# Transformer layer with self-attention, cross-attention and a routed mixture-of-experts feed-forward

A Trainium2 kernel in raw Bass, and a series of changes to it. Each change is traced through the code, then its result is given.

Each of the five engines runs its own instruction stream inside one `nc.Block()`, and named semaphores are the only ordering between them. A loop over `B` batches normalizes rows, runs banded self-attention and cross-attention with operands split into high and low parts, and records the routing choices. A loop over four blocks of `NB` = 512 rows then computes the shared expert, and a loop over eight groups of `EU` = 4 experts gathers rows, runs the expert matmuls and scatters with accumulate. Most working tiles are slices of one SBUF `arena` that different phases reuse, and the PSUM tiles such as `pv` and `duo` are shared between matmul results and their readers. `hold` waits for a loop-dependent count through a register, and `const_ready` marks the end of the setup.

## The inputs

The reference program's inputs, by name, type and shape:

~~~text
x: float32 [8, 256, 512]
ctx_512: float32 [8, 256, 128]
L0_attn_Wq: float32 [512, 512]
L0_attn_Wkv: float32 [512, 256]
L0_attn_Wo: float32 [512, 512]
L0_attn_bo: float32 [512]
L0_ffn_gate_w: float32 [32, 512]
L0_ffn_gate_bias: float32 [32]
L0_ffn_w1: float32 [32, 512, 256]
L0_ffn_w2: float32 [32, 256, 512]
L0_ffn_w3: float32 [32, 512, 256]
L0_ffn_shared_gate: float32 [512, 512]
L0_ffn_shared_up: float32 [512, 512]
L0_ffn_shared_down: float32 [512, 512]
~~~

## The kernel

This version passes the check below. Parts that the changes do not touch are left out, as marked.

~~~python
import numpy as np
import concourse.bass as bass
from concourse import mybir
from contextlib import ExitStack
F32 = mybir.dt.float32
F32R = mybir.dt.float32r
BF16 = mybir.dt.bfloat16
U32 = mybir.dt.uint32
ALU = mybir.AluOpType
ACT = mybir.ActivationFunctionType
AX = mybir.AxisListType
P = 128
B, S, D = 8, 256, 512
N = B * S
NT = N // P
DC = D // P
H, KVH, HD = 16, 4, 32
REP = H // KVH
GLOB, HALF = 64, 64
SQ = S - GLOB
XH, XKV, XD = 32, 8, 16
XREP = XH // XKV
NE, TOPK, F, CAP = 32, 4, 256, 128
GRP = 4
EPG = NE // GRP
EPS = 1e-5
NEG = -1e30
SPLIT_ROWS = 3 * HD
ALIBI_ROWS = 4
SHIFT_ROWS = 2
XSPLIT_ROWS = 6 * XD
EU = 4
NB = 512
ABSENT = 65535
TANH_HALF = 0.5
def _round_bits(a, bits):
    a = np.asarray(a, np.float64)
    m, e = np.frexp(a)
    return np.ldexp(np.rint(m * 2.0 ** bits) / 2.0 ** bits, e).astype(np.float32)
def constants():
    p = np.arange(P)
    upper = np.where(p[None, :] > p[:, None], 0.0, NEG).astype(np.float32)
    masks = np.stack([np.tile(upper, (1, 4)), np.tile(upper.T, (1, 4))], 1)
# ... lines 44 to 58 left out
    iota = np.tile(np.arange(NE, dtype=np.float32), (P, 1))
    small = np.concatenate([np.tile(first, (P, 1)), iota], 1)
# ... lines 61 to 65 left out
def build(nc, x, ctx, wq, wkv, wo, bo, gw, gb, w1, w2, w3, sg, su, sd,
          c_masks, c_mats, c_qrows, c_krows, c_small, c_token, c_slots, out):
    st = ExitStack()
    def sb(name, shape, dt=F32):
        return st.enter_context(nc.sbuf_tensor(name, shape, dt))
    def ps(name, cols):
        return st.enter_context(nc.psum_tensor(name, [P, cols], F32))
    def sem(name):
        return st.enter_context(nc.semaphore(name))
    def dram(name, shape, dt=F32):
        return nc.dram_tensor(name, shape, dt, kind="Internal").ap()
    with st:
# ... lines 78 to 103 left out
        ARENA = 27 * 1024
        arena = sb("arena", [P, ARENA])
        top = [0]
        def place(cols, shape=None, dt=F32):
            a = arena[:, top[0]:top[0] + cols]
            top[0] += cols
            assert top[0] <= ARENA, top[0]
            if dt is not F32:
                a = a.bitcast(dt)
            return a
# ... lines 114 to 175 left out
        ht_sh = place(DC * NB).rearrange("p (c n) -> p c n", c=DC)
        th_sh, ga_sh = place(NB), place(NB)
        top[0] -= DC * NB + 2 * NB
        xgt = [place(D).rearrange("p (c n) -> p c n", c=DC) for r in range(2)]
        th_e = [place(F) for r in range(2)]
# ... lines 181 to 184 left out
        top[0] = ring_at
        big_oh = place(NT * TOPK * NE).rearrange("p (t k e) -> p t k e", t=NT, k=TOPK)
        big_pr = place(NT * TOPK * NE).rearrange("p (t k e) -> p t k e", t=NT, k=TOPK)
        cum = [place(NT * NE) for _ in range(2)]
        pos = place(NT * NE)
        posk, drop, slot, tot, wgt = (place(NT * TOPK) for _ in range(5))
        slot_u = place(NT * TOPK, dt=U32)
        top[0] = attention_top
        xg = [place(D) for _ in range(2)]
# ... lines 194 to 200 left out
        pv = [po[:, 0:512], po[:, 512:1024]]
        names = """const_in const_moved const_ready clear x_in w_in ffn_in ctx_in
            ln_stats ln_rstd xn1 abs_sum diag x_t xt_ready cw_t cwb_ready k_t k_split v_t v_ready q_t q_split
            bo_added kd_out ks_in qd_out qs_in s_unit s_max m_t m_rows shift_in st_unit e_ready pv_done at_ready
            wo_done x1 xn2 c_t c_hi c_rem c_mid c_split vx_ready kxd_out kxs_in n_t n_hi n_rem n_mid n_split
# ... lines 206 to 212 left out
        wg_in = [sem(f"wg_in{r}") for r in range(EU)]
        xg_in = [sem(f"xg_in{r}") for r in range(2)]
        y_out = sem("y_out")
        block = st.enter_context(nc.Block())
        def tile(b, t, n=1):
            return res[:, bass.ds(b * (2 * D) + t * D, n * D)]
        wait_register = {}
        def hold(engine, semaphore, count):
            if engine.engine not in wait_register:
                wait_register[engine.engine] = engine.alloc_register("wait_count")
            engine.reg_mov(wait_register[engine.engine], count)
            engine.wait_ge(s["const_ready"], 1)
            engine.wait_ge(semaphore, wait_register[engine.engine])
        @block.sync
        def _(sp):
            def go(dst, src, signal):
                sp.dma_start(dst, src).then_inc(s[signal], 16)
            go(res[:, :].rearrange("p (t d) -> p t d", t=NT), x.rearrange("b (u p) d -> p (b u) d", p=P), "x_in")
            go(xn[:, 0:2 * P], c_mats, "const_in")
            go(xr[:, 0:1024].rearrange("p (a n) -> p a n", a=2), c_masks, "const_in")
            go(small[:], c_small, "const_in")
            go(token[:], c_token, "const_in")
            go(gb_s[:], gb.rearrange("(o n) -> o n", o=1).broadcast_to([P, NE]), "const_in")
            go(bo_s[:], bo.rearrange("(o n) -> o n", o=1).broadcast_to([P, D]), "const_in")
            go(arena[96:102, ex_at:ex_at + 2 * KVH * P].rearrange("p (a h n) -> p a h n", a=2, h=KVH), c_krows,
               "const_in")
            go(arena[96:100, 0:H * SQ].rearrange("p (h n) -> p h n", h=H), c_qrows, "const_in")
            sp.wait_ge(s["const_moved"], 1)
            for dst, src in ((wq_s, wq), (wkv_s, wkv), (wo_s, wo), (gw_s[:], gw)):
                go(dst, src.rearrange("(c p) n -> p c n", p=P), "w_in")
            go(sd_s, sd.rearrange("(c p) n -> p c n", p=P), "ffn_in")
            go(slot_table, c_slots, "init_out")
            with sp.Fori(0, B) as b:
                hold(sp, s["c_split"], b)
                hold(sp, s["vx_ready"], b)
                go(ctx_s.rearrange("p (t n) -> p t n", t=2),
                   ctx[bass.ds(b, 1)].rearrange("o (t p) n -> p (o t) n", p=P), "ctx_in")
                hold(sp, s["k_split"], b + 1)
                go(kd[0], kh.bitcast(F32), "kd_out")
                go(kd[1], kl.bitcast(F32), "kd_out")
                hold(sp, s["kd_out"], b * 32 + 32)
                for n, part in enumerate((0, 1, 0)):
                    for blk, j0 in enumerate((P, GLOB)):
                        go(ks[n * HD:n * HD + HD, blk].bitcast(F32),
                           kd[part].rearrange("(g d) t -> d g t", d=HD)[:, :, j0:j0 + P], "ks_in")
                hold(sp, s["q_split"], b + 1)
                go(qd[0].rearrange("(c p) t -> p c t", p=P), qh.bitcast(F32), "qd_out")
                go(qd[1].rearrange("(c p) t -> p c t", p=P), ql.bitcast(F32), "qd_out")
                hold(sp, s["qd_out"], b * 32 + 32)
                for n, part in enumerate((0, 0, 1)):
                    go(qs[n * HD:n * HD + HD].bitcast(F32), qd[part].rearrange("(h d) t -> d h t", d=HD), "qs_in")
                hold(sp, s["c_split"], b + 1)
                for n in range(3):
                    go(kxd[n], kp[n], "kxd_out")
                hold(sp, s["kxd_out"], b * 48 + 48)
                for n, part in enumerate((0, 1, 0, 1, 2, 0)):
                    go(kxs[n * XD:n * XD + XD], kxd[part].rearrange("(g d) t -> d g t", d=XD), "kxs_in")
                hold(sp, s["m_rows"], b + 1)
                go(qs[100:101].bitcast(F32), nmh[:].bitcast(F32), "shift_in")
                go(qs[101:102].bitcast(F32), nml[:].bitcast(F32), "shift_in")
                hold(sp, s["n_split"], b + 1)
                for n in range(3):
                    go(qxd[n].rearrange("(c p) t -> p c t", p=P), xp[n].rearrange("p (c t) -> p c t", c=DC),
                       "qxd_out")
                hold(sp, s["qxd_out"], b * 48 + 48)
                for n, part in enumerate((0, 0, 1, 1, 0, 2)):
                    go(qxs[n * XD:n * XD + XD], qxd[part].rearrange("(h d) t -> d h t", d=XD), "qxs_in")
                hold(sp, s["x_rows"], b + 1)
                go(qxs[96:97], nxh[:], "xshift_in")
                go(qxs[97:98], nxl[:], "xshift_in")
                hold(sp, s["xn3"], b + 1)
                go(xnd[bass.ds(b * S, S)].rearrange("(t p) d -> p t d", p=P), xn.rearrange("p (t d) -> p t d", t=2),
                   "xnd_out")
            sp.wait_ge(s["wo_done"], B)
            for dst, src in ((sg_s, sg), (su_s, su)):
                go(dst, src.rearrange("(c p) n -> p c n", p=P), "ffn_in")
            with sp.Fori(0, N // NB) as n:
                hold(sp, s["res_final"], n * 4 + 4)
                go(out.rearrange("b (u p) d -> p (b u) d", p=P)[:, bass.ds(n * 4, 4)],
                   res[:, bass.ds(n * 4 * D, 4 * D)].rearrange("p (t d) -> p t d", t=4), "base_out")
            sp.wait_ge(s["sc_out"], NT * TOPK * 16)
            with sp.Fori(0, NE // EU) as i:
                for r in range(EU):
                    hold(sp, s["down_done"], i * EU)
                    e = i * EU + r
                    sp.dma_start(iw[r][:], slot_table[bass.ds(e * CAP, CAP)]).then_inc(iw_in[r], 16)
                    w13 = h13[r].rearrange("p c (a f) -> p c a f", a=2)
                    sp.dma_start(w13[:, :, 0], w1[bass.ds(e, 1)].rearrange("o (p c) f -> p (o c) f", c=DC)
                                 ).then_inc(wg_in[r], 16)
                    sp.dma_start(w13[:, :, 1], w3[bass.ds(e, 1)].rearrange("o (p c) f -> p (o c) f", c=DC)
                                 ).then_inc(wg_in[r], 16)
                    sp.dma_start(h2[r], w2[bass.ds(e, 1)].rearrange("o (p c) d -> p (o c) d", c=2)
                                 ).then_inc(wg_in[r], 16)
                hold(sp, y_out, i * (EU * 16) + EU * 16)
            sp.wait_ge(s["base_out"], N // NB * 16)
            sp.wait_ge(s["xnd_out"], B * 16)
        @block.gpsimd
        def _(pool):
            def norm_scale(count):
                pool.wait_ge(s["ln_stats"], count)
                nc.gpsimd.tensor_tensor(rstd[:], mv[:, :, 1], power[:], ALU.pow).then_inc(s["ln_rstd"], 1)
            pool.wait_ge(s["x_in"], 16)
            nc.gpsimd.memset(ones[:], 1.0)
            nc.gpsimd.memset(onesb[:], 1.0)
            nc.gpsimd.memset(vx, 1.0)
            for r in range(2):
                op = nc.gpsimd.memset(xg[r], 0.0)
            op.then_inc(s["clear"], 1)
            pool.wait_ge(s["clear"], 1)
            nc.gpsimd.memset(kxs[96:98], 1.0).then_inc(s["clear"], 1)
            pool.wait_ge(s["clear"], 2)
            pool.wait_ge(s["const_moved"], 1)
            nc.gpsimd.memset(power[:], -0.5).then_inc(s["const_ready"], 1)
            with pool.Fori(0, B) as b:
                norm_scale(b * 3 + 1)
                pool.wait_ge(s["xn1"], b + 1)
                for t in range(2):
                    op = nc.gpsimd.tensor_tensor(tile(b, t), tile(b, t), bo_s[:], ALU.add)
                op.then_inc(s["bo_added"], 1)
                norm_scale(b * 3 + 2)
                norm_scale(b * 3 + 3)
            pool.wait_ge(s["slot_ready"], 1)
            pool.wait_ge(s["init_out"], 16)
            with pool.Fori(0, NT) as t:
                pool.wait_ge(s["sc_out"], t * (TOPK * 16))
                nc.gpsimd.tensor_copy(si[:], slot_u[:, bass.ds(t * TOPK, TOPK)])
                nc.gpsimd.tensor_copy(sdat[:, :, 0], token[:, bass.ds(t, 1)].broadcast_to([P, TOPK]))
                nc.gpsimd.tensor_copy(sdat[:, :, 1].bitcast(F32), wgt[:, bass.ds(t * TOPK, TOPK)]
                                      ).then_inc(s["si_ready"], 1)
                hold(pool, s["si_ready"], t + 1)
                for k in range(TOPK):
                    nc.gpsimd.indirect_dma_start(
                        slot_table, bass.IndirectOffsetOnAxis(ap=si[:, k:k + 1], axis=0), sdat[:, k, :], None,
                        bounds_check=NE * CAP - 1, oob_is_err=False).then_inc(s["sc_out"], 16)
            pool.wait_ge(s["base_out"], N // NB * 16)
            pool.wait_ge(s["xnd_out"], B * 16)
            flat = out.rearrange("b s d -> (b s) d")
            def gather(i, r):
                hold(pool, iw_in[r], i * 16 + 16)
                if r < 2:
                    hold(pool, s["xe_t"], i * EU)
                else:
                    hold(pool, s["xe_t"], i * EU + r - 1)
                nc.gpsimd.indirect_dma_start(xg[r % 2], None, xnd, bass.IndirectOffsetOnAxis(ap=iw[r][:, 0:1], axis=0),
                                             bounds_check=N - 1, oob_is_err=False).then_inc(xg_in[r % 2], 16)
            with pool.Fori(0, NE // EU) as i:
                gather(i, 0)
                gather(i, 1)
                for r in range(EU):
                    if r + 2 < EU:
                        gather(i, r + 2)
                    hold(pool, s["y_ready"], i * EU + r + 1)
                    hold(pool, y_out, i * (EU * 16) + r * 16)
                    nc.gpsimd.indirect_dma_start(flat, bass.IndirectOffsetOnAxis(ap=iw[r][:, 0:1], axis=0), ye[r % 2],
                                                 None, bounds_check=N - 1, oob_is_err=False,
                                                 compute_op=ALU.add).then_inc(y_out, 16)
                hold(pool, y_out, i * (EU * 16) + EU * 16)
        @block.scalar
        def _(act):
            def copy(dst, src, signal, func=ACT.Copy, **kw):
                nc.scalar.activation(dst, src, func, **kw).then_inc(s[signal], 1)
            act.wait_ge(s["const_in"], 8 * 16)
            nc.scalar.activation(ident[:], xn[:, 0:P], ACT.Copy)
            nc.scalar.activation(identb[:], xn[:, 0:P], ACT.Copy)
            nc.scalar.activation(trib[:], xn[:, P:2 * P], ACT.Copy)
            nc.scalar.activation(masks[:], xr[:, 0:1024].rearrange("p (a n) -> p a n", a=2), ACT.Copy)
            nc.scalar.activation(ks[96:102], arena[96:102, ex_at:ex_at + 2 * KVH * P].rearrange(
                "p (a h n) -> p a h n", a=2, h=KVH), ACT.Copy)
            nc.scalar.activation(qs[96:100], arena[96:100, 0:H * SQ].rearrange("p (h n) -> p h n", h=H), ACT.Copy
                                 ).then_inc(s["const_moved"], 1)
            with act.Fori(0, B) as b:
                act.wait_ge(s["xn1"], b + 1)
                for t in range(2):
                    copy(junk, xn[:, t * D:t * D + D], "abs_sum", ACT.Abs, accum_out=asum[:, t:t + 1])
                    act.wait_ge(s["abs_sum"], b * 3 + t + 1)
                copy(asum[:], asum[:], "abs_sum", ACT.Exp, scale=-1.0)
                act.wait_ge(s["x_t"], b + 1)
                copy(xt, pt[:].rearrange("p (c n) -> p c n", c=DC), "xt_ready")
                act.wait_ge(s["cw_t"], b + 1)
                copy(cwb, pv[0][:, 0:S], "cwb_ready", scale=float(HD) ** -0.5)
                act.wait_ge(s["v_t"], b + 1)
                copy(vs, pb[:, 0:3 * P].rearrange("p (s n) -> p s n", s=3), "v_ready")
                act.wait_ge(s["ctx_in"], b * 16 + 16)
                copy(vx[:, :, :, 0:XD], ctx_s.rearrange("p (t h c) -> p t h c", t=2, h=XKV), "vx_ready")
                act.wait_ge(s["c_t"], b + 1)
                copy(kp[0], pv[1][:, 0:S], "c_hi")
                act.wait_ge(s["c_rem"], b + 1)
                copy(kp[1], kr, "c_mid")
                for u in range(8):
                    act.wait_ge(s["st_unit"], b * 8 + u + 1)
                    if u >= 4:
                        act.wait_ge(s["pv_done"], b * 4 + (u - 4) // 2 + 1)
                    copy(e4[u % 4], quad[u % 4], "e_ready", ACT.Exp)
                act.wait_ge(s["n_t"], b + 1)
                copy(xp[0], pt[:], "n_hi")
                act.wait_ge(s["n_rem"], b + 1)
                copy(xp[1], xr, "n_mid")
                for u in range(16):
                    act.wait_ge(s["xst_unit"], b * 16 + u + 1)
                    if u >= 3:
                        act.wait_ge(s["xpv_done"], b * 16 + u - 2)
                    copy(ex[u % 3], duo[u % 2][:], "xe_ready", ACT.Exp, scale=float(XD) ** -0.5)
                    if u % 4 == 1 and u > 4:
                        pair = u // 4 - 1
                        act.wait_ge(s["xpv_done"], b * 16 + pair * 4 + 4)
                        copy(ox[:, pair * 512:pair * 512 + 512], pv[pair % 2], "ox_ready")
                act.wait_ge(s["xpv_done"], b * 16 + 16)
                copy(ox[:, 3 * 512:4 * 512], pv[1], "ox_ready")
                act.wait_ge(s["t3_t"], b + 1)
                copy(xt3[:, :, bass.ds(b * S, S)], pt[:].rearrange("p (c n) -> p c n", c=DC), "xt3_ready")
                act.wait_ge(s["g_mm"], b + 1)
                copy(gl[:], pv[0][0:NE, 0:S], "gl_ready")
                act.wait_ge(s["g_t"], b + 1)
                act.wait_ge(s["sc_read"], b)
                copy(sc[:], pv[1][:, 0:2 * NE].rearrange("p (t e) -> p t e", t=2), "th_ready", ACT.Tanh, scale=0.5)
            with act.Fori(0, N // NB) as n:
                for m in range(DC):
                    act.wait_ge(s["sh_gu"], n * DC + m + 1)
                    act.wait_ge(s["sh_h"], n * DC + m)
                    copy(th_sh, duo[m % 2][:, 0:NB], "sh_th", ACT.Tanh, scale=0.5)
            with act.Fori(0, NE // EU) as i:
                for r in range(EU + 1):
                    if r < EU:
                        act.wait_ge(s["xe_t"], i * EU + r + 1)
                        if r >= 2:
                            act.wait_ge(s["up_done"], i * EU + r - 1)
                        copy(xgt[r % 2], pt[:, r % 2 * 512:r % 2 * 512 + 512].rearrange("p (c n) -> p c n", c=DC),
                             "xe_tr")
                    if r > 0:
                        q = r - 1
                        act.wait_ge(s["up_done"], i * EU + q + 1)
                        if q >= 2:
                            act.wait_ge(s["h_done"], i * EU + q - 1)
                        copy(th_e[q % 2], quad[q % 2][:, 0:F], "th_done", ACT.Tanh, scale=0.5)
                        act.wait_ge(s["ht_t"], i * EU + q + 1)
                        if q >= 2:
                            act.wait_ge(s["down_done"], i * EU + q - 1)
                        copy(hte[q % 2], pv[q % 2][:, 0:2 * P].rearrange("p (c n) -> p c n", c=2), "ht_ready")
        @block.vector
        def _(dve):
            v = nc.vector
            chain = {"base": 0, "n": 0}
            def link(ins):
                chain["n"] += 1
                ins.then_inc(s["dve"], 1)
                hold(dve, s["dve"], chain["base"] + chain["n"])
            def norm(b, count, signal):
                for t in range(2):
                    link(v.bn_stats(bnst[:, t, :], tile(b, t)))
                for t in range(2):
                    op = v.bn_aggr(mv[:, t, :], bnst[:, t, :])
                link(op)
                v.tensor_scalar(mv[:, :, 1], mv[:, :, 1], EPS, None, ALU.add).then_inc(s["ln_stats"], 1)
                dve.wait_ge(s["ln_rstd"], count)
                dve.wait_ge(s["ln_stats"], count)
                for t in range(2):
                    op = v.tensor_scalar(xn[:, t * D:t * D + D], tile(b, t), mv[:, t, 0:1], rstd[:, t:t + 1],
                                         ALU.subtract, ALU.mult)
                op.then_inc(s[signal], 1)
            dve.wait_ge(s["x_in"], 16)
            dve.wait_ge(s["const_ready"], 1)
            STEPS = 48
            with dve.Fori(0, B) as b:
                chain["base"], chain["n"] = b * STEPS, 0
                hold(dve, s["t3_t"], b)
                hold(dve, s["xnd_out"], b * 16)
                norm(b, b * 3 + 1, "xn1")
                dve.wait_ge(s["abs_sum"], b * 3 + 3)
                link(v.tensor_scalar(asum[:], asum[:], 1.0, None, ALU.add))
                link(v.reciprocal(asum[:], asum[:]))
                for t in range(2):
                    op = v.tensor_scalar(dg[:, t * P:t * P + P], ident[:], asum[:, t:t + 1], None, ALU.mult)
                op.then_inc(s["diag"], 1)
                dve.wait_ge(s["k_t"], b + 1)
# ... lines 487 to 489 left out
                dve.wait_ge(s["q_t"], b + 1)
                dve.wait_ge(s["cwb_ready"], b + 1)
                dve.wait_ge(s["xo_t"], b * 2)
                link(v.tensor_tensor(qf, pa[:].rearrange("p (c n) -> p c n", c=DC)[:, :, 0:SQ],
# ... lines 494 to 573 left out
                link(v.tensor_tensor(oh[:], iota.unsqueeze(1).unsqueeze(1).broadcast_to([P, 2, TOPK, NE]),
                                     idf[:].unsqueeze(3).broadcast_to([P, 2, TOPK, NE]), ALU.is_equal))
                with nc.allow_low_precision(reason="each sum is 0 or 1"):
                    v.reduce_sum(mall[:, bass.ds(b * 2 * NE, 2 * NE)], oh[:].rearrange("p t k e -> p t e k"), AX.X)
                v.tensor_tensor(ohs[:], oh[:], sc[:].unsqueeze(2).broadcast_to([P, 2, TOPK, NE]), ALU.mult
# ... lines 579 to 586 left out
            for n, d in enumerate((1, 2, 4, 8)):
                a, c = cum[n % 2], cum[(n + 1) % 2]
                v.tensor_copy(c[:, 0:d * NE], a[:, 0:d * NE])
                link(v.tensor_tensor(c[:, d * NE:], a[:, d * NE:], a[:, 0:(NT - d) * NE], ALU.add))
            link(v.tensor_copy(pos[:, 0:NE], pv[0][:, 0:NE]))
            link(v.tensor_tensor(pos[:, NE:], pv[0][:, NE:], cum[0][:, 0:(NT - 1) * NE], ALU.add))
            idv = idall[:].rearrange("p (t k) -> p t k", t=NT)
            link(v.tensor_tensor(big_oh, iota.unsqueeze(1).unsqueeze(1).broadcast_to([P, NT, TOPK, NE]),
                                 idv.unsqueeze(3).broadcast_to([P, NT, TOPK, NE]), ALU.is_equal))
            link(v.tensor_tensor(big_pr, big_oh, pos.rearrange("p (t e) -> p t e", t=NT).unsqueeze(2).broadcast_to(
                [P, NT, TOPK, NE]), ALU.mult))
            link(v.reduce_sum(posk, big_pr.rearrange("p t k e -> p (t k) e"), AX.X))
            link(v.tensor_scalar(drop, posk, CAP - 0.5, 1e6, ALU.is_gt, ALU.mult))
            link(v.scalar_tensor_tensor(slot, idall[:], float(CAP), posk, ALU.mult, ALU.add))
            link(v.tensor_tensor(slot, slot, drop, ALU.add))
            link(v.tensor_copy(slot_u, slot))
            scv = scall[:].rearrange("p (t k) -> p t k", t=NT)
            link(v.reduce_sum(tot[:, 0:NT], scv, AX.X))
            link(v.tensor_scalar(tot[:, 0:NT], tot[:, 0:NT], 1e-20, None, ALU.add))
            link(v.reciprocal(tot[:, 0:NT], tot[:, 0:NT]))
            v.scalar_tensor_tensor(wgt.rearrange("p (t k) -> p t k", t=NT), scv, 2.0,
                                   tot[:, 0:NT].unsqueeze(2).broadcast_to([P, NT, TOPK]), ALU.mult, ALU.mult
                                   ).then_inc(s["slot_ready"], 1)
            with dve.Fori(0, N // NB) as n:
                for m in range(DC):
                    dve.wait_ge(s["sh_th"], n * DC + m + 1)
                    dve.wait_ge(s["sh_down"], n * 4)
                    chain2 = v.scalar_tensor_tensor(ga_sh, th_sh, 1.0, duo[m % 2][:, 0:NB], ALU.add, ALU.mult)
                    chain2.then_inc(s["route"], 1)
                    dve.wait_ge(s["route"], n * DC + m + 2)
                    v.scalar_tensor_tensor(ht_sh[:, m, :], ga_sh, 0.5, duo[m % 2][:, NB:2 * NB], ALU.mult, ALU.mult
                                           ).then_inc(s["sh_h"], 1)
                for t in range(4):
                    dve.wait_ge(s["sh_down"], n * 4 + t + 1)
                    cols = res[:, bass.ds(n * (4 * D) + t * D, D)]
                    v.tensor_tensor(cols, cols, pt[:, t % 2 * D:t % 2 * D + D], ALU.add).then_inc(s["res_final"], 1)
            with dve.Fori(0, NE // EU) as i:
                for r in range(EU + 1):
                    if r < EU:
                        dve.wait_ge(s["th_done"], i * EU + r + 1)
                        if r >= 2:
                            dve.wait_ge(s["ht_t"], i * EU + r - 1)
                        v.scalar_tensor_tensor(th_e[r % 2], th_e[r % 2], 1.0, quad[r % 2][:, 0:F], ALU.add, ALU.mult
# ... lines 630 to 643 left out
        def _(pe):
            mm, tr = nc.tensor.matmul, nc.tensor.transpose
            def transpose_norm(signal):
                for t in range(2):
                    for c in range(DC):
                        op = tr(pt[:, c * S + t * P:c * S + t * P + P], xn[:, t * D + c * P:t * D + c * P + P], ident[:])
                op.then_inc(s[signal], 1)
            pe.wait_ge(s["const_ready"], 1)
            pe.wait_ge(s["w_in"], 4 * 16)
            with pe.Fori(0, B) as b:
                pe.wait_ge(s["xn1"], b + 1)
                pe.wait_ge(s["xt3_ready"], b)
                transpose_norm("x_t")
                pe.wait_ge(s["diag"], b + 1)
                pe.wait_ge(s["gl_ready"], b)
                for t in range(2):
                    op = mm(pv[0][:, t * P:t * P + P], ones[:], dg[:, t * P:t * P + P], start=True, stop=True)
                op.then_inc(s["cw_t"], 1)
                pe.wait_ge(s["xt_ready"], b + 1)
                pe.wait_ge(s["cwb_ready"], b + 1)
                for c in range(DC):
                    op = mm(pv[0][:, S:2 * S], wkv_s[:, c, 0:P], xt[:, c, :], start=c == 0, stop=c == DC - 1)
                op.then_inc(s["k_t"], 1)
                for ch in range(DC):
                    for c in range(DC):
                        op = mm(pa[:, ch * S:ch * S + SQ], wq_s[:, c, ch * P:ch * P + P], xt[:, c, GLOB:S],
# ... lines 670 to 698 left out
                rows += SHIFT_ROWS
                def keyed(u):
                    g, blk = u // 2, u % 2
                    if u >= 4:
                        pe.wait_ge(s["e_ready"], b * 8 + u - 3)
                    mm(quad[u % 4], identb[:], masks[:, 1 - blk, :], start=True, stop=False)
                    mm(quad[u % 4], ks[0:rows, blk, g, :], qs[0:rows, g * 4:g * 4 + 4, blk * GLOB:blk * GLOB + P],
                       start=False, stop=True).then_inc(s["st_unit"], 1)
                def weigh(g):
                    pe.wait_ge(s["e_ready"], b * 8 + 2 * g + 2)
                    if g >= 2:
# ... lines 710 to 763 left out
                rows = XSPLIT_ROWS + SHIFT_ROWS
                def xkeyed(u):
                    kv, t = u // 2, u % 2
                    if u >= 2:
                        pe.wait_ge(s["xe_ready"], b * 16 + u - 1)
                    for h in range(2):
                        op = mm(duo[u % 2][:, h * 512:h * 512 + 512], kxs[0:rows, kv, t * P:t * P + P],
                                qxs[0:rows, kv * 4 + 2 * h:kv * 4 + 2 * h + 2, :], start=True, stop=True)
                    op.then_inc(s["xst_unit"], 1)
                def xweigh(u):
                    kv, t = u // 2, u % 2
                    pe.wait_ge(s["xe_ready"], b * 16 + u + 1)
                    if u >= 8 and u % 4 == 0:
                        pe.wait_ge(s["ox_ready"], b * 4 + u // 4 - 1)
                    for h in range(4):
                        op = mm(pv[kv // 2 % 2][h * 32:h * 32 + 32, kv % 2 * S:kv % 2 * S + S], vx[:, t, kv, :],
                                ex[u % 3][:, h * S:h * S + S], start=t == 0, stop=t == 1, tile_position=(0, h * 32))
                    op.then_inc(s["xpv_done"], 1)
# ... lines 782 to 800 left out
                    op = tr(pv[1][:, t * NE:t * NE + NE], gl[:, t * P:t * P + P], ident[0:NE, 0:NE])
                op.then_inc(s["g_t"], 1)
            pe.wait_ge(s["route"], 1)
            mm(pv[0], trib[:], mall[:], start=True, stop=True)
            mm(pv[1], onesb[:], mall[:], start=True, stop=True).then_inc(s["m_count"], 1)
            pe.wait_ge(s["ffn_in"], 3 * 16)
            with pe.Fori(0, N // NB) as n:
                for m in range(DC):
                    if m < 2:
                        pe.wait_ge(s["sh_h"], n * DC)
                    else:
                        pe.wait_ge(s["sh_h"], n * DC + m - 1)
                    for half, w in enumerate((sg_s, su_s)):
                        for c in range(DC):
                            op = mm(duo[m % 2][:, half * NB:half * NB + NB], w[:, c, m * P:m * P + P],
                                    xt3[:, c, bass.ds(n * NB, NB)], start=c == 0, stop=c == DC - 1)
                    op.then_inc(s["sh_gu"], 1)
                pe.wait_ge(s["sh_h"], n * DC + DC)
                for t in range(4):
# ... lines 820 to 823 left out
                    for c in range(DC):
                        op = mm(pt[:, t % 2 * D:t % 2 * D + D], ht_sh[:, c, t * P:t * P + P], sd_s[:, c, :],
                                start=c == 0, stop=c == DC - 1)
                    op.then_inc(s["sh_down"], 1)
            pe.wait_ge(s["res_final"], N // NB * 4)
            pe.wait_ge(s["slot_ready"], 1)
            with pe.Fori(0, NE // EU) as i:
                def bring(r):
                    pe.wait_ge(xg_in[r % 2], i * (EU // 2 * 16) + r // 2 * 16 + 16)
                    pe.wait_ge(s["xe_tr"], i * EU + max(r - 1, 0))
                    for c in range(DC):
                        op = tr(pt[:, r % 2 * 512 + c * P:r % 2 * 512 + c * P + P],
                                xg[r % 2].rearrange("p (n c) -> p c n", c=DC)[:, c, :], ident[:])
                    op.then_inc(s["xe_t"], 1)
                def down(r):
                    pe.wait_ge(s["ht_ready"], i * EU + r + 1)
                    pe.wait_ge(s["y_ready"], i * EU + max(r - 1, 0))
                    for c in range(2):
                        op = mm(quad[2 + r % 2], hte[r % 2][:, c, :], h2[r][:, c, :], start=c == 0, stop=c == 1)
                    op.then_inc(s["down_done"], 1)
# ... lines 844 to 862 left out
_INS = ["x", "ctx_512", "L0_attn_Wq", "L0_attn_Wkv", "L0_attn_Wo", "L0_attn_bo", "L0_ffn_gate_w", "L0_ffn_gate_bias",
        "L0_ffn_w1", "L0_ffn_w2", "L0_ffn_w3", "L0_ffn_shared_gate", "L0_ffn_shared_up", "L0_ffn_shared_down"]
def kernel(**inputs):
    import numpy as _np
    import concourse.bacc as _bacc
    from concourse import mybir as _mybir
    from concourse.bass_utils import run_bass_kernel_spmd as _run
    nc = _bacc.Bacc("TRN2", target_bir_lowering=False, num_devices=1)
    arrays, args = {}, []
# ... lines 872 to 874 left out
    for name, a in given.items():
        a = _np.ascontiguousarray(a)
        arrays[f"in_{name}"] = a
        args.append(nc.dram_tensor(f"in_{name}", a.shape, _mybir.dt.from_np(a.dtype), kind="ExternalInput").ap())
    o = nc.dram_tensor("out_0", (B, S, D), _mybir.dt.float32, kind="ExternalOutput").ap()
# ... lines 880 to 883 left out
~~~

## The check

Each version is built for the chip and then run in the instruction-level simulator with its race detector on. The run must end, and the outputs must be finite and agree with the reference within bounds. A version can fail by a data race (a PSUM bank conflict among them), a semaphore race, a deadlock, NaN or inf, wrong values, a read of memory that it has not written, or a refusal by the build. The simulator fills memory that was never written with NaN and refuses most reads of bytes that still belong to an earlier tile.

## Change 1, to the kernel above

~~~diff
--- before.py
+++ after.py
@@ -216,8 +216,17 @@
         block = st.enter_context(nc.Block())
         def tile(b, t, n=1):
             return res[:, bass.ds(b * (2 * D) + t * D, n * D)]
+        def peeled(engine, count):
+            def run(body):
+                body(0)
+                with engine.Fori(1, count) as i:
+                    body(i)
+            return run
         wait_register = {}
         def hold(engine, semaphore, count):
+            if isinstance(count, int):
+                engine.wait_ge(semaphore, count)
+                return
             if engine.engine not in wait_register:
                 wait_register[engine.engine] = engine.alloc_register("wait_count")
             engine.reg_mov(wait_register[engine.engine], count)
@@ -242,7 +251,8 @@
                 go(dst, src.rearrange("(c p) n -> p c n", p=P), "w_in")
             go(sd_s, sd.rearrange("(c p) n -> p c n", p=P), "ffn_in")
             go(slot_table, c_slots, "init_out")
-            with sp.Fori(0, B) as b:
+            @peeled(sp, B)
+            def _(b):
                 hold(sp, s["c_split"], b)
                 hold(sp, s["vx_ready"], b)
                 go(ctx_s.rearrange("p (t n) -> p t n", t=2),
@@ -286,12 +296,14 @@
             sp.wait_ge(s["wo_done"], B)
             for dst, src in ((sg_s, sg), (su_s, su)):
                 go(dst, src.rearrange("(c p) n -> p c n", p=P), "ffn_in")
-            with sp.Fori(0, N // NB) as n:
+            @peeled(sp, N // NB)
+            def _(n):
                 hold(sp, s["res_final"], n * 4 + 4)
                 go(out.rearrange("b (u p) d -> p (b u) d", p=P)[:, bass.ds(n * 4, 4)],
                    res[:, bass.ds(n * 4 * D, 4 * D)].rearrange("p (t d) -> p t d", t=4), "base_out")
             sp.wait_ge(s["sc_out"], NT * TOPK * 16)
-            with sp.Fori(0, NE // EU) as i:
+            @peeled(sp, NE // EU)
+            def _(i):
                 for r in range(EU):
                     hold(sp, s["down_done"], i * EU)
                     e = i * EU + r
@@ -323,7 +335,8 @@
             pool.wait_ge(s["clear"], 2)
             pool.wait_ge(s["const_moved"], 1)
             nc.gpsimd.memset(power[:], -0.5).then_inc(s["const_ready"], 1)
-            with pool.Fori(0, B) as b:
+            @peeled(pool, B)
+            def _(b):
                 norm_scale(b * 3 + 1)
                 pool.wait_ge(s["xn1"], b + 1)
                 for t in range(2):
@@ -333,7 +346,8 @@
                 norm_scale(b * 3 + 3)
             pool.wait_ge(s["slot_ready"], 1)
             pool.wait_ge(s["init_out"], 16)
-            with pool.Fori(0, NT) as t:
+            @peeled(pool, NT)
+            def _(t):
                 pool.wait_ge(s["sc_out"], t * (TOPK * 16))
                 nc.gpsimd.tensor_copy(si[:], slot_u[:, bass.ds(t * TOPK, TOPK)])
                 nc.gpsimd.tensor_copy(sdat[:, :, 0], token[:, bass.ds(t, 1)].broadcast_to([P, TOPK]))
@@ -355,7 +369,8 @@
                     hold(pool, s["xe_t"], i * EU + r - 1)
                 nc.gpsimd.indirect_dma_start(xg[r % 2], None, xnd, bass.IndirectOffsetOnAxis(ap=iw[r][:, 0:1], axis=0),
                                              bounds_check=N - 1, oob_is_err=False).then_inc(xg_in[r % 2], 16)
-            with pool.Fori(0, NE // EU) as i:
+            @peeled(pool, NE // EU)
+            def _(i):
                 gather(i, 0)
                 gather(i, 1)
                 for r in range(EU):
@@ -380,7 +395,8 @@
                 "p (a h n) -> p a h n", a=2, h=KVH), ACT.Copy)
             nc.scalar.activation(qs[96:100], arena[96:100, 0:H * SQ].rearrange("p (h n) -> p h n", h=H), ACT.Copy
                                  ).then_inc(s["const_moved"], 1)
-            with act.Fori(0, B) as b:
+            @peeled(act, B)
+            def _(b):
                 act.wait_ge(s["xn1"], b + 1)
                 for t in range(2):
                     copy(junk, xn[:, t * D:t * D + D], "abs_sum", ACT.Abs, accum_out=asum[:, t:t + 1])
@@ -425,12 +441,14 @@
                 act.wait_ge(s["g_t"], b + 1)
                 act.wait_ge(s["sc_read"], b)
                 copy(sc[:], pv[1][:, 0:2 * NE].rearrange("p (t e) -> p t e", t=2), "th_ready", ACT.Tanh, scale=0.5)
-            with act.Fori(0, N // NB) as n:
+            @peeled(act, N // NB)
+            def _(n):
                 for m in range(DC):
                     act.wait_ge(s["sh_gu"], n * DC + m + 1)
                     act.wait_ge(s["sh_h"], n * DC + m)
                     copy(th_sh, duo[m % 2][:, 0:NB], "sh_th", ACT.Tanh, scale=0.5)
-            with act.Fori(0, NE // EU) as i:
+            @peeled(act, NE // EU)
+            def _(i):
                 for r in range(EU + 1):
                     if r < EU:
                         act.wait_ge(s["xe_t"], i * EU + r + 1)
@@ -472,7 +490,8 @@
             dve.wait_ge(s["x_in"], 16)
             dve.wait_ge(s["const_ready"], 1)
             STEPS = 48
-            with dve.Fori(0, B) as b:
+            @peeled(dve, B)
+            def _(b):
                 chain["base"], chain["n"] = b * STEPS, 0
                 hold(dve, s["t3_t"], b)
                 hold(dve, s["xnd_out"], b * 16)
@@ -607,7 +626,8 @@
             v.scalar_tensor_tensor(wgt.rearrange("p (t k) -> p t k", t=NT), scv, 2.0,
                                    tot[:, 0:NT].unsqueeze(2).broadcast_to([P, NT, TOPK]), ALU.mult, ALU.mult
                                    ).then_inc(s["slot_ready"], 1)
-            with dve.Fori(0, N // NB) as n:
+            @peeled(dve, N // NB)
+            def _(n):
                 for m in range(DC):
                     dve.wait_ge(s["sh_th"], n * DC + m + 1)
                     dve.wait_ge(s["sh_down"], n * 4)
@@ -620,7 +640,8 @@
                     dve.wait_ge(s["sh_down"], n * 4 + t + 1)
                     cols = res[:, bass.ds(n * (4 * D) + t * D, D)]
                     v.tensor_tensor(cols, cols, pt[:, t % 2 * D:t % 2 * D + D], ALU.add).then_inc(s["res_final"], 1)
-            with dve.Fori(0, NE // EU) as i:
+            @peeled(dve, NE // EU)
+            def _(i):
                 for r in range(EU + 1):
                     if r < EU:
                         dve.wait_ge(s["th_done"], i * EU + r + 1)
@@ -650,7 +671,8 @@
                 op.then_inc(s[signal], 1)
             pe.wait_ge(s["const_ready"], 1)
             pe.wait_ge(s["w_in"], 4 * 16)
-            with pe.Fori(0, B) as b:
+            @peeled(pe, B)
+            def _(b):
                 pe.wait_ge(s["xn1"], b + 1)
                 pe.wait_ge(s["xt3_ready"], b)
                 transpose_norm("x_t")
~~~

The change adds `peeled`, which emits a loop body once with index 0 and then under `Fori(1, count)`, applies it to most loops, and gives `hold` an integer path without `const_ready`. Two things are to be checked: whether every integer `hold` still follows what `const_ready` ordered, such as the memsets of `vx` and `kxs`, and whether peeled bodies keep semaphore counts aligned with the tensor engine's remaining `Fori` loops.

In body(0) the sync engine's holds on `c_split` and `vx_ready` have count 0 and pass at once, after `sp.wait_ge(s["const_moved"], 1)`. That lets the first `ctx_s` load run ahead of `const_ready`. Every memset value (`vx`, `kxs[96:98]`, `power`, `ones`, `onesb`, `xg`) is still needed after later `ctx_s` loads, so none shares bytes with it. The `kxs` loads fill rows 0 to 95 only. Act writes `vx` after `xn1` reaches 1, and the vector engine raises `xn1` past its own `dve.wait_ge(s["const_ready"], 1)`. Pool itself raises `const_ready`. No integer hold loses an order it needs.

`peeled` emits index 0 and then 1 to count - 1, so the trips are 1 + 7 for `B`, 1 + 3 for `N // NB` and 1 + 7 for `NE // EU`. The tensor engine's remaining loops wait for `sh_h` up to 3 * 4 + 4 = 16, and four vector bodies raise it 16 times. They wait for each `xg_in` up to 7 * 32 + 32 = 256, and eight Pool bodies raise it by 2 * 16 each. The counts stay aligned.

Verdict: it passes the check.

Result: the version passed the check.

## Change 2, on top of change 1

~~~diff
--- before.py
+++ after.py
@@ -826,7 +826,8 @@
             mm(pv[0], trib[:], mall[:], start=True, stop=True)
             mm(pv[1], onesb[:], mall[:], start=True, stop=True).then_inc(s["m_count"], 1)
             pe.wait_ge(s["ffn_in"], 3 * 16)
-            with pe.Fori(0, N // NB) as n:
+            @peeled(pe, N // NB)
+            def _(n):
                 for m in range(DC):
                     if m < 2:
                         pe.wait_ge(s["sh_h"], n * DC)
@@ -849,7 +850,8 @@
                     op.then_inc(s["sh_down"], 1)
             pe.wait_ge(s["res_final"], N // NB * 4)
             pe.wait_ge(s["slot_ready"], 1)
-            with pe.Fori(0, NE // EU) as i:
+            @peeled(pe, NE // EU)
+            def _(i):
                 def bring(r):
                     pe.wait_ge(xg_in[r % 2], i * (EU // 2 * 16) + r // 2 * 16 + 16)
                     pe.wait_ge(s["xe_tr"], i * EU + max(r - 1, 0))
~~~

The change replaces the tensor engine's shared-expert and routed-expert `Fori` loops with `peeled` bodies, each emitted once at index 0 and then looped from 1. Two things are to be checked: whether `bring` and `down` use the intended `i` and thresholds on `xg_in`, `xe_tr`, `ht_ready` and `y_ready` in both copies, and whether `sh_gu` and `sh_down` receive the same increments in the same order as before.

`bring` and `down` are defined inside the body, so the first copy closes over `i` = 0 and the second over the loop value from 1 to 7. In copy 0, `bring` waits for `xg_in[r % 2]` at 16, 16, 32, 32, and Pool's two gathers per slot supply 32 per trip, so trip `i` starts from `i` * 32. The `xe_tr` threshold is `i * EU + max(r - 1, 0)`; the scalar engine raises it four times per body, which matches the step of 4. `ht_ready` is also raised four times per scalar body against `i * EU + r + 1`, and `y_ready` uses the numbering of Pool's `i * EU + r + 1`. All of these are direct `pe.wait_ge` calls, so the integer path of `hold` plays no part.

In the shared part the body raises `sh_gu` once per `m` and `sh_down` once per `t`. Indices 0, then 1 to 3, give 16 of each in the same order. The scalar engine's last `sh_gu` threshold is 3 * 4 + 3 + 1 = 16, and the vector engine's last on `sh_down` is also 16. Counts and owners agree in both copies.

Verdict: it passes the check.

Result: the version passed the check.

## Change 3, to the kernel above

~~~diff
--- before.py
+++ after.py
@@ -237,7 +237,7 @@
             go(arena[96:102, ex_at:ex_at + 2 * KVH * P].rearrange("p (a h n) -> p a h n", a=2, h=KVH), c_krows,
                "const_in")
             go(arena[96:100, 0:H * SQ].rearrange("p (h n) -> p h n", h=H), c_qrows, "const_in")
-            sp.wait_ge(s["const_moved"], 1)
+            sp.wait_ge(s["const_ready"], 1)
             for dst, src in ((wq_s, wq), (wkv_s, wkv), (wo_s, wo), (gw_s[:], gw)):
                 go(dst, src.rearrange("(c p) n -> p c n", p=P), "w_in")
             go(sd_s, sd.rearrange("(c p) n -> p c n", p=P), "ffn_in")
~~~

The change makes the sync engine wait for `const_ready` instead of `const_moved` before it issues the weight loads. Two things are to be checked: whether `const_ready` can be reached without any transfer that the sync engine issues after this wait, and whether `const_ready` reaching 1 implies that the constants staged in `arena`, `xn` and `xr` have been copied out.

Pool raises `const_ready` on `nc.gpsimd.memset(power[:], -0.5)`. Before it, Pool waits for `x_in` at 16, `clear` at 1 and 2, and `const_moved` at 1. The `clear` counts come from Pool's own memsets. `x_in` comes from the first `go` of the sync engine. `const_moved` comes from the scalar engine after `act.wait_ge(s["const_in"], 8 * 16)`, and the sync engine issues exactly eight `const_in` transfers, all above the changed wait. Nothing on this path needs `w_in`, `ffn_in` or `init_out`, which come after it, so the wait is always released.

The staged constants are read by six activations: three from `xn`, one from `xr` and two from `arena`. `const_moved` is attached to the sixth. The Trainium skill's PSUM page states that engine-attached updates fire on instruction completion, and the kernel above already releases the same loads on this count and passes the check. Since Pool passes `const_moved` before the `power` memset, `const_ready` at 1 implies that point and also the completed memsets. The weight loads therefore overwrite nothing still in use.

Verdict: it passes the check.

Result: the version passed the check.

## Change 4, on top of change 2

~~~diff
--- before.py
+++ after.py
@@ -640,8 +640,7 @@
                     dve.wait_ge(s["sh_down"], n * 4 + t + 1)
                     cols = res[:, bass.ds(n * (4 * D) + t * D, D)]
                     v.tensor_tensor(cols, cols, pt[:, t % 2 * D:t % 2 * D + D], ALU.add).then_inc(s["res_final"], 1)
-            @peeled(dve, NE // EU)
-            def _(i):
+            with dve.Fori(0, NE // EU) as i:
                 for r in range(EU + 1):
                     if r < EU:
                         dve.wait_ge(s["th_done"], i * EU + r + 1)
@@ -671,8 +670,7 @@
                 op.then_inc(s[signal], 1)
             pe.wait_ge(s["const_ready"], 1)
             pe.wait_ge(s["w_in"], 4 * 16)
-            @peeled(pe, B)
-            def _(b):
+            with pe.Fori(0, B) as b:
                 pe.wait_ge(s["xn1"], b + 1)
                 pe.wait_ge(s["xt3_ready"], b)
                 transpose_norm("x_t")
~~~

The change returns the vector engine's routed-expert loop and the tensor engine's loop over `B` from `peeled` to plain `Fori` loops starting at 0. Two things are to be checked: whether `keyed` and `xkeyed` each read the intended value of `rows` once the body is no longer a function, and whether the vector loop's waits on `th_done` and `ht_t` match the counts that the peeled loops produce.

`rows += SHIFT_ROWS` stands before `keyed`, and `rows = XSPLIT_ROWS + SHIFT_ROWS` stands before `xkeyed`. Both helpers read `rows` when they are called during the build. In the `with` form the name belongs to the enclosing `_(pe)` and the text is traced once, so it takes the same values in the same order as in one call of the function. `xkeyed` gets 96 + 2 = 98, which covers `kxs[96:98]` and `qxs[96:98]`; the addition before `keyed` brings in the two rows `qs[100:102]`. The loop value `b` runs from 0 to 7, so thresholds such as `xn1` at `b + 1` run from 1 to 8.

The scalar engine raises `th_done` four times per body over eight bodies, 32 in all. The vector loop waits for `i * EU + r + 1`, ending at 7 * 4 + 4 = 32. Its `ht_t` threshold for `r >= 2` is `i * EU + r - 1`, the count of expert `r - 2`. Across trips, the scalar engine waits for `ht_t` at `i * EU + 4` before its next body, so a later `th_done` already follows all four. Every count is met.

Verdict: it passes the check.

Result: the version passed the check.

## Change 5, to the kernel above

~~~diff
--- before.py
+++ after.py
@@ -357,10 +357,9 @@
                                              bounds_check=N - 1, oob_is_err=False).then_inc(xg_in[r % 2], 16)
             with pool.Fori(0, NE // EU) as i:
                 gather(i, 0)
-                gather(i, 1)
                 for r in range(EU):
-                    if r + 2 < EU:
-                        gather(i, r + 2)
+                    if r + 1 < EU:
+                        gather(i, r + 1)
                     hold(pool, s["y_ready"], i * EU + r + 1)
                     hold(pool, y_out, i * (EU * 16) + r * 16)
                     nc.gpsimd.indirect_dma_start(flat, bass.IndirectOffsetOnAxis(ap=iw[r][:, 0:1], axis=0), ye[r % 2],
@@ -383,8 +382,9 @@
             with act.Fori(0, B) as b:
                 act.wait_ge(s["xn1"], b + 1)
                 for t in range(2):
-                    copy(junk, xn[:, t * D:t * D + D], "abs_sum", ACT.Abs, accum_out=asum[:, t:t + 1])
-                    act.wait_ge(s["abs_sum"], b * 3 + t + 1)
+                    op = nc.scalar.activation(junk, xn[:, t * D:t * D + D], ACT.Abs, accum_out=asum[:, t:t + 1])
+                op.then_inc(s["abs_sum"], 1)
+                act.wait_ge(s["abs_sum"], b * 2 + 1)
                 copy(asum[:], asum[:], "abs_sum", ACT.Exp, scale=-1.0)
                 act.wait_ge(s["x_t"], b + 1)
                 copy(xt, pt[:].rearrange("p (c n) -> p c n", c=DC), "xt_ready")
@@ -477,7 +477,7 @@
                 hold(dve, s["t3_t"], b)
                 hold(dve, s["xnd_out"], b * 16)
                 norm(b, b * 3 + 1, "xn1")
-                dve.wait_ge(s["abs_sum"], b * 3 + 3)
+                dve.wait_ge(s["abs_sum"], b * 2 + 2)
                 link(v.tensor_scalar(asum[:], asum[:], 1.0, None, ALU.add))
                 link(v.reciprocal(asum[:], asum[:]))
                 for t in range(2):
@@ -660,7 +660,6 @@
                     op = mm(pv[0][:, t * P:t * P + P], ones[:], dg[:, t * P:t * P + P], start=True, stop=True)
                 op.then_inc(s["cw_t"], 1)
                 pe.wait_ge(s["xt_ready"], b + 1)
-                pe.wait_ge(s["cwb_ready"], b + 1)
                 for c in range(DC):
                     op = mm(pv[0][:, S:2 * S], wkv_s[:, c, 0:P], xt[:, c, :], start=c == 0, stop=c == DC - 1)
                 op.then_inc(s["k_t"], 1)
~~~

The change issues gathers one expert ahead instead of two, signals `abs_sum` once for both Abs activations, and drops the tensor engine's `cwb_ready` wait before the `k_t` matmuls. Two things are to be checked: whether both activations, sharing `junk`, are safely ordered and complete when `abs_sum` reaches `b * 2 + 1`, and whether matmuls into `pv[0][:, S:2 * S]` are safe beside the copy into `cwb`.

Both activations of the `t` loop write the whole of `junk`, the first with `asum[:, 0:1]` as accumulator output and the second with `asum[:, 1:2]`. The signal is on `op` after the loop, so only the second one raises `abs_sum`. `act.wait_ge(s["abs_sum"], b * 2 + 1)` also stands after both. Nothing between them waits for the first write of `junk`, and the first carries no signal to wait for. Their place in one queue does not close the gap: the Trainium skill's page on ScalarE activation LUTs says that back-to-back ACTIVATEs overlap. At `b` = 0 the second write of `junk` is therefore unordered against the first. The sums go to separate columns, so the clash is on the elementwise output alone and breaks the check's ordering rule.

`pv[0]` takes a whole 512-column matmul output, which is one PSUM bank. The `k_t` matmuls now write its columns 256 to 511 without waiting for `cwb_ready`, while the `cwb` copy reads columns 0 to 255. That is a second unordered pair. It comes later, because `cw_t` needs `diag`, and `diag` follows `abs_sum`. The race on `junk` is met first.

Verdict: it fails with a data race.

Result: the version failed with a data race.

~~~text
RaceCondition: Single-core race (core 0)
WRITE(arena) without proper synchronization with prior op WRITE(arena) which is Activation instruction #7, but this WRITE is only synchronized with Activation instructions through #6.
Prior Instruction I-516 : ACT Activation wait:S[xn1]>=R[Activation_tmp_513] out=[dt.float32@arena_set+24064:[[27648, 128], [1, 512]], dt.float32@asum_set:[[2, 128], [1, 1]]] in=[dt.float32@arena_set+5120:[[27648, 128], [1, 512]], 0, 1, 0] func=ActivationFunctionType.Abs 
Current Instruction I-517 : ACT Activation out=[dt.float32@arena_set+24064:[[27648, 128], [1, 512]], dt.float32@asum_set+1:[[2, 128], [1, 1]]] in=[dt.float32@arena_set+5632:[[27648, 128], [1, 512]], 0, 1, 0] func=ActivationFunctionType.Abs  update:S[abs_sum]++1
~~~

## Change 6, to the kernel above

~~~diff
--- before.py
+++ after.py
@@ -477,7 +477,7 @@
                 hold(dve, s["t3_t"], b)
                 hold(dve, s["xnd_out"], b * 16)
                 norm(b, b * 3 + 1, "xn1")
-                dve.wait_ge(s["abs_sum"], b * 3 + 3)
+                dve.wait_ge(s["abs_sum"], b * 2 + 2)
                 link(v.tensor_scalar(asum[:], asum[:], 1.0, None, ALU.add))
                 link(v.reciprocal(asum[:], asum[:]))
                 for t in range(2):
~~~

The change lowers the vector engine's wait on `abs_sum` from `b * 3 + 3` to `b * 2 + 2` and leaves the scalar engine's increments as they are. Two things are to be checked: whether `abs_sum` reaching `b * 2 + 2` implies that the Exp over `asum` of the same `b` has completed, and whether the in-place `tensor_scalar` and `reciprocal` on `asum` are ordered against every scalar engine write of it.

The scalar engine raises `abs_sum` three times per `b`: once for each Abs through `copy`, then once for the Exp. At `b` = 0 the changed wait asks for 2, which the second Abs supplies, and the Exp is the third. The same count also releases `act.wait_ge(s["abs_sum"], b * 3 + t + 1)` in front of the Exp. So a count of 2 says nothing about the Exp. At `b` = 2 the threshold of 6 is already reached when the trip begins.

`asum` is then changed in place by both engines. The vector engine adds 1, waits in `link`, and takes the reciprocal; the scalar engine writes `exp(-asum)` over the same columns with no order against either step. `asum` holds sums of 512 normalized magnitudes, in the hundreds, so the Exp stores 0 in fp32. When that store lands between the addition and the reciprocal, the 1 just added is lost and the reciprocal is taken of 0. Each `asum[:, t:t + 1]`, 128 per-partition scalars, then reaches the `dg` product as infinity.

Verdict: it produces NaN or inf.

Result: the version produced NaN or inf.

~~~text
NonfiniteError: asum has 128 nonfinite elements, 100%
~~~

## Change 7, to the kernel above

~~~diff
--- before.py
+++ after.py
@@ -216,8 +216,17 @@
         block = st.enter_context(nc.Block())
         def tile(b, t, n=1):
             return res[:, bass.ds(b * (2 * D) + t * D, n * D)]
+        def peeled(engine, count):
+            def run(body):
+                body(0)
+                with engine.Fori(1, count) as i:
+                    body(i)
+            return run
         wait_register = {}
         def hold(engine, semaphore, count):
+            if isinstance(count, int):
+                engine.wait_ge(semaphore, count)
+                return
             if engine.engine not in wait_register:
                 wait_register[engine.engine] = engine.alloc_register("wait_count")
             engine.reg_mov(wait_register[engine.engine], count)
~~~

The change defines an unused helper `peeled` and makes `hold` issue a direct `wait_ge`, without the register or the `const_ready` wait, when its count is a Python integer. Two things are to be checked: whether each `hold` with an integer count, as in `link` after the loop over `B`, runs on an engine already past `const_ready`, and whether `wait_register` is still set before every wait on a loop expression.

Every loop here is still a `Fori`, so the holds inside them have counts built from `b`, `t`, `n` or `i` and keep the register path. `peeled` emits nothing until it is called. The integer path is taken by `link` after the loop over `B`, which runs on the vector engine. That engine executed `dve.wait_ge(s["const_ready"], 1)` before the loop, and again in every register hold within it. Pool raises `const_ready` once and it stays at 1, so the omitted wait has already been satisfied. The direct wait still asks `s["dve"]` for `chain["base"] + chain["n"]`, the number that the register would have held, so each step still follows the one before it.

`wait_register` is filled by the first hold that is not an integer on each engine, in the statement just above its `reg_mov`. On the vector engine that is `hold(dve, s["t3_t"], b)` at the top of the `B` loop. Each register wait has its own `reg_mov` in front of it, so an integer hold in between leaves no stale count to be used. Order and thresholds are unchanged.

Verdict: it passes the check.

Result: the version passed the check.
